# VectorE program tail: a block transpose of a query tile into the silu scratch after the last output adds

A Trainium2 kernel in raw Bass, reviewed for correctness before it was run.

## The reference

~~~python
import numpy as np
import jax
import jax.numpy as jnp
def _softmax(x, axis=-1):
    return jax.nn.softmax(x, axis=axis)
def _gelu(x):
    return jax.nn.gelu(x, approximate=True)
def _silu(x):
    return jax.nn.silu(x)
def _sigmoid(x):
    return jax.nn.sigmoid(x)
def _layernorm(x, axis=-1, eps=1e-05):
    m = jnp.mean(x, axis=axis, keepdims=True)
    v = jnp.var(x, axis=axis, keepdims=True)
    return (x - m) / jnp.sqrt(v + eps)
def _scatter_add(tgt, idx, src, axis=0):
    return tgt.at[idx].add(src)
def _segment_sum(src, seg, n):
    return jax.ops.segment_sum(src, seg, n)
kernel_name = 'mk_seq_preln_d1_jaxref_r4_29c9e0'
def setup_inputs(seed: int=0):
    np.random.seed(seed)
    _w = jnp.asarray
    def _L0_attn_setup():
        import jax, jax.numpy as jnp
        import numpy as np
        NUM_HEADS = 16
        def _l2_normalize_complex(z):
            n = jnp.sqrt(jnp.sum(jnp.abs(z) ** 2, axis=-1, keepdims=True))
            return z / n
        key = jax.random.key(seed)
        k1, k2, k3, k4 = jax.random.split(key, 4)
        B, S, D = (4, 1024, 512)
        scale = 1.0 / np.sqrt(D)
        return {'x': jax.random.normal(k1, (B, S, D), dtype=jnp.float32), 'W_q': jax.random.normal(k2, (D, D), dtype=jnp.float32) * scale, 'W_kv': jax.random.normal(k3, (D, D), dtype=jnp.float32) * scale, 'W_o': jax.random.normal(k4, (D, D), dtype=jnp.float32) * scale}
    _L0_attn_in = _L0_attn_setup()
    def _L0_ffn_setup():
        import jax, jax.numpy as jnp
        import numpy as np
        B, S, H, I = (1, 64, 512, 1536)
        def _quantized_matmul(x, w, scale):
            wq = w.astype(jnp.float8_e4m3fn).astype(x.dtype)
            y = jnp.einsum('bsi,io->bso', x, wq)
            return y * scale
        key = jax.random.key(seed)
        ks = jax.random.split(key, 7)
        return {'x': jax.random.normal(ks[0], (B, S, H), dtype=jnp.float32), 'gate_w': jax.random.normal(ks[1], (H, I), dtype=jnp.float32) * 0.02, 'up_w': jax.random.normal(ks[2], (H, I), dtype=jnp.float32) * 0.02, 'down_w': jax.random.normal(ks[3], (I, H), dtype=jnp.float32) * 0.02, 'gate_scale': jax.random.uniform(ks[4], (I,), dtype=jnp.float32, minval=0.5, maxval=1.5), 'up_scale': jax.random.uniform(ks[5], (I,), dtype=jnp.float32, minval=0.5, maxval=1.5), 'down_scale': jax.random.uniform(ks[6], (H,), dtype=jnp.float32, minval=0.5, maxval=1.5)}
    _L0_ffn_in = _L0_ffn_setup()
    _d = {'L0_attn_x': _L0_attn_in['x'], 'L0_attn_W_q': _L0_attn_in['W_q'], 'L0_attn_W_kv': _L0_attn_in['W_kv'], 'L0_attn_W_o': _L0_attn_in['W_o'], 'L0_ffn_gate_w': _L0_ffn_in['gate_w'], 'L0_ffn_up_w': _L0_ffn_in['up_w'], 'L0_ffn_down_w': _L0_ffn_in['down_w'], 'L0_ffn_gate_scale': _L0_ffn_in['gate_scale'], 'L0_ffn_up_scale': _L0_ffn_in['up_scale'], 'L0_ffn_down_scale': _L0_ffn_in['down_scale']}
    _x0 = _d['L0_attn_x']
    _d['L0_attn_x'] = jax.random.normal(jax.random.fold_in(jax.random.key(seed), 1), (4, 512, 512), dtype=_x0.dtype)
    del _x0
    return _d
def reference(L0_attn_x, L0_attn_W_q, L0_attn_W_kv, L0_attn_W_o, L0_ffn_gate_w, L0_ffn_up_w, L0_ffn_down_w, L0_ffn_gate_scale, L0_ffn_up_scale, L0_ffn_down_scale):
    def _L0_attn_ref(x, W_q, W_kv, W_o):
        import jax, jax.numpy as jnp
        import numpy as np
        NUM_HEADS = 16
        def _l2_normalize_complex(z):
            n = jnp.sqrt(jnp.sum(jnp.abs(z) ** 2, axis=-1, keepdims=True))
            return z / n
        B, S, D = x.shape
        H = NUM_HEADS
        hd = D // H
        q = (x @ W_q.T).reshape(B, S, H, hd)
        kv = (x @ W_kv.T).reshape(B, S, H, hd)
        qf = jnp.fft.fft(q, axis=-1)
        kvf = jnp.fft.fft(kv, axis=-1)
        qf = _l2_normalize_complex(qf)
        kvf = _l2_normalize_complex(kvf)
        kvf = jnp.cumsum(kvf, axis=1)
        qv = qf * kvf
        values_hat = jnp.fft.ifft(qv, axis=-1).real.astype(x.dtype)
        values_hat = values_hat.reshape(B, S, D)
        return values_hat @ W_o.T
    def _L0_ffn_ref(x, gate_w, up_w, down_w, gate_scale, up_scale, down_scale):
        import jax, jax.numpy as jnp
        import numpy as np
        B, S, H, I = (1, 64, 512, 1536)
        def _quantized_matmul(x, w, scale):
            wq = w.astype(jnp.float8_e4m3fn).astype(x.dtype)
            y = jnp.einsum('bsi,io->bso', x, wq)
            return y * scale
        gate = jax.nn.silu(_quantized_matmul(x, gate_w, gate_scale))
        up = _quantized_matmul(x, up_w, up_scale)
        fuse = gate * up
        return _quantized_matmul(fuse, down_w, down_scale)
    x = L0_attn_x
    x = x + _L0_attn_ref(_layernorm(x, axis=-1), L0_attn_W_q, L0_attn_W_kv, L0_attn_W_o)
    x = x + _L0_ffn_ref(_layernorm(x, axis=-1), L0_ffn_gate_w, L0_ffn_up_w, L0_ffn_down_w, L0_ffn_gate_scale, L0_ffn_up_scale, L0_ffn_down_scale)
    return x
_drawn_inputs = setup_inputs
def setup_inputs(seed=0):
    import zlib
    import numpy as np
    out = dict(_drawn_inputs(seed))
    spreads = {}
    factors = {}
    for name, (base, spread) in spreads.items():
        noise = np.random.default_rng([zlib.crc32(name.encode()), seed]).standard_normal(out[name].shape)
        drawn = base * np.exp(spread * noise) if base else spread * noise
        out[name] = jnp.asarray(drawn.astype(out[name].dtype))
    for name, factor in factors.items():
        out[name] = (out[name] * factor).astype(out[name].dtype)
    return out
~~~

## The kernel before

This version passed the check below.

Parts that the change does not touch are left out, as marked.

~~~python
import numpy as np
import concourse.bass as bass
from concourse import mybir
from contextlib import ExitStack
F32 = mybir.dt.float32
F32R = mybir.dt.float32r
F16 = mybir.dt.float16
F8 = mybir.dt.float8e4
ALU = mybir.AluOpType
ACT = mybir.ActivationFunctionType
AX = mybir.AxisListType
P = 128
NB = 4
NT = 4
KT = 4
D = 512
NI = 12
NH = 16
HD = 32
EPS = 1e-5
def constants():
    n = np.arange(HD)[:, None]
# ... lines 23 to 40 left out
NPR = 18
STAGE = (("n0", 0), ("n0", 1), ("x1", 0), ("x1", 1), ("g1", 0), ("g1", 1), ("g2", 0), ("g2", 1), ("e", 0),
         ("e", 1), ("e", 2), ("n1", 0), ("n1", 1), ("n1", 0), ("n1", 1), ("e", 0), ("e", 1), ("e", 2))
def tenancies():
    order = [("fold", w, k) for w in range(2) for k in range(KT)]
    order += [("qk", 0, t, w) for t in range(NT) for w in range(2)]
    order += [("wo", j) for j in range(KT)] + [("tri", 0, 0), ("tri", 0, 1)]
    order += [("pT", 0, 0), ("tri", 0, 2), ("tri", 0, 3), ("pT", 0, 1), ("o", 0, 0), ("pT", 0, 2), ("o", 0, 1),
              ("pT", 0, 3), ("o", 0, 2), ("o", 0, 3), ("hT", 0, 0), ("hT", 0, 1), ("qk", 1, 0, 0), ("hT", 0, 2),
              ("hT", 0, 3), ("qk", 1, 0, 1)]
    first = len(order)
    for b in range(1, NB):
        if b > 1:
            order += [("qk", b, 0, w) for w in range(2)]
        order += [("qk", b, t, w) for t in (1, 2, 3) for w in range(2)]
        order += [("tri", b, 0)]
        for t in range(NT):
# ... lines 58 to 68 left out
def build(nc, x, xT, w_q, w_kv, woT, gate_w, up_w, down_w, gs_d, us_d, ds_d, cst_d, cst2_d, out):
    ctx = ExitStack()
    with ctx:
        def sb(name, shape, dt):
            return ctx.enter_context(nc.sbuf_tensor(name, shape, dt))
        def sem(name):
            return ctx.enter_context(nc.semaphore(name))
# ... lines 76 to 81 left out
        xTs = sb("xTs", [P, 2, KT, 512], F32R)
        qk = sb("qk", [P, NT, 2, 512], F32)
        ks = sb("ks", [P, 2, NT, 512], F16)
        tu = sb("tu", [P, 2, 512], F32)
# ... lines 86 to 88 left out
        fu = sb("fu", [P, 2, 2, 512], F32R)
        sl = sb("sl", [P, 2, 512], F32)
        ff = sb("ff", [P, 2, 512], F32)
        ds = sb("ds", [P, 512], F32)
# ... lines 93 to 102 left out
        S = sb("S", [P, NT, 32], F32)
# ... lines 104 to 110 left out
        ident = cst[:, 128:256]
        cst2 = sl[:, :, :].rearrange("p a n -> p (a n)")[:, 0:384]
        inv = cst2[:, 0:128]
        stage = hT[:, 1, :, :, :].rearrange("p a k n -> p (a k n)").bitcast(F32).rearrange("p (s n) -> p s n", s=4)
# ... lines 115 to 117 left out
        def bank(name):
            return ctx.enter_context(nc.psum_tensor(name, [P, 512], F32))
        bd = [bank(f"bd{i}") for i in range(NT)]
        bg, bu = bank("bg"), bank("bu")
        ba = [bank("ba0"), bank("ba1")] + [bg, bu] + bd
        s_fold, s_qk, s_tri, s_pT, s_o, s_hT = (sem("pe_" + n) for n in ("fold", "qk", "tri", "pT", "o", "hT"))
        s_g, s_u, s_d, s_wohi, s_wolo = (sem("pe_" + n) for n in ("g", "u", "d", "wohi", "wolo"))
        a_cen, a_wf, a_x, a_sq, a_cp, a_ks, a_row = (sem("act_" + n) for n in ("cen", "wf", "x", "sq", "cp", "ks", "row"))
        a_pT, a_hT, a_silu, a_fu, a_wohi, a_wolo = (sem("act_" + n) for n in ("pT", "hT", "silu", "fu", "wohi", "wolo"))
        a_rt1, a_rt2, a_tr, a_minus, a_half = (sem("act_" + n) for n in ("rt1", "rt2", "tr", "minus", "half"))
        v_one, v_cen, v_cst, v_wf = (sem("dve_" + n) for n in ("one", "cen", "cst", "wf"))
        v_sum, v_mv1, v_n1, v_kn, v_qn, v_T, v_U = (sem("dve_" + n) for n in ("sum", "mv1", "n1", "kn", "qn", "T", "U"))
        v_pT, v_h, v_mv2, v_n2, v_hn, v_hT = (sem("dve_" + n) for n in ("pT", "h", "mv2", "n2", "hn", "hT"))
# ... lines 131 to 149 left out
        AT, BEFORE, LEAVES = tenancies()
# ... lines 151 to 171 left out
        def emptied(piece):
# ... lines 173 to 175 left out
            if kind == "wo":
                return a_wolo, at[0] + 1
            if kind == "qk":
                return a_cp, 8 * at[0] + 2 * at[1] + at[2] + 1
            return {"tri": v_U, "pT": v_pT, "o": v_h, "hT": v_hT}[kind], 4 * at[0] + at[1] + 1
# ... lines 181 to 185 left out
        T_OWN = [False, True, False, True] + [True] * 12
# ... lines 187 to 222 left out
        def pe_qk(e, b, t, w):
            i = AT["qk", b, t, w]
            vacant(e, ("qk", b, t, w))
            for k in range(KT):
                for part_x, part_w in ((0, 0), (0, 1), (1, 0)):
# ... lines 228 to 246 left out
        def pe_pT(e, b, t):
# ... lines 248 to 250 left out
            for j in range(KT):
                m = e.transpose(ba[i][:, P * j:P * j + P], qk[:, t, 0, P * j:P * j + P], ident)
            m.then_inc(s_pT, 1)
        def pe_o(e, b, t):
# ... lines 255 to 265 left out
        def pe_hT(e, b, t):
# ... lines 267 to 269 left out
            for k in range(KT):
                m = e.transpose(ba[i][:, P * k:P * k + P], qk[:, t, 1, P * k:P * k + P], ident)
            m.then_inc(s_hT, 1)
        def pe_wo_high(e, j):
            i = AT["wo", j]
# ... lines 275 to 491 left out
        def act_qk(e, b, t, w):
            n = 8 * b + 2 * t + w
            i = AT["qk", b, t, w]
            e.wait_ge(s_qk, n + 1)
            if n > 1:
# ... lines 497 to 500 left out
            if b > 0:
                if w == 0:
                    e.wait_ge(s_pT, 4 * (b - 1) + t + 1)
                else:
                    e.wait_ge(s_hT, 4 * (b - 1) + t + 1)
            e.activation(qk[:, t, w, :], ba[i][:, :], ACT.Copy).then_inc(a_cp, 1)
        def act_sqrt1(e, b, ts):
            g = slice(ts[0], ts[-1] + 1)
# ... lines 509 to 516 left out
        def act_ks(e, b, t):
# ... lines 518 to 523 left out
            elif b > 1:
                e.wait_ge(s_tri, 4 * (b - 1) + t + 1)
            e.activation(ks[:, 0, t, :], qk[:, t, 1, :], ACT.Copy).then_inc(a_ks, 1)
        def act_row(e, b, t):
            if b == 0 or t == NT - 1:
                return
            e.wait_ge(s_tri, 4 * b + t + 1)
            e.activation(qk[96:128, t, 1, :], ba[AT["tri", b, t]][96:128, :], ACT.Copy).then_inc(a_row, 1)
            e.wait_ge(a_row, 3 * (b - 1) + t + 1)
            e.dma_start(qk[0:1, t, 1, :], qk[127:128, t, 1, :]).then_inc(d_carry, 16)
        def act_pT(e, b, t):
            slot = pT_at(b, t)
# ... lines 536 to 541 left out
        def act_hT(e, b, t):
            src = ba[AT["hT", b, t]][:, :].rearrange("p (k n) -> p k n", k=KT)
            e.wait_ge(s_hT, 4 * b + t + 1)
            if t == 0:
                if b == 0:
# ... lines 547 to 553 left out
        def act_silu(e, n):
# ... lines 555 to 559 left out
            if n > 1:
                e.wait_ge(v_f, n - 1)
            e.activation(sl[:, n % 2, :], bg[:, :], ACT.Silu, scale=gs[:, i:i + 1]).then_inc(a_silu, 1)
        def act_fu(e, n):
            e.wait_ge(v_f, n + 1)
# ... lines 565 to 576 left out
        def act_first_root(e):
            e.wait_ge(v_one, 1)
            e.activation(Q[:, 0, 1:2], Q[:, 0, 0:1], ACT.Sqrt)
        def act_minus(e):
# ... lines 581 to 855 left out
        def dve_scale(e, b, t, w):
            e.wait_ge(v_n1, 8 * n1_of(b, t) + 8)
            e.wait_ge(a_cp, 8 * b + 2 * t + w + 1)
            e.tensor_tensor(split_heads(qk[:, t, w, :]), split_heads(qk[:, t, w, :]), head_scale(t, w),
                            ALU.mult).then_inc(v_kn if w else v_qn, 1)
        def dve_product(e, b, t):
            n = 4 * b + t
            bank_ = ba[AT["tri", b, t]]
            qn, own = qk[:, t, 0, :], T_OWN[n]
            buf = tu if own else ff
            T, U = buf[:, 0, :], buf[:, 1, :]
# ... lines 867 to 904 left out
        def dve_hn(e, b, t):
            e.wait_ge(v_n2, 5 * n1_of(b, t) + 5)
            e.wait_ge(p_ks, 4 * b + NT)
            e.tensor_scalar(qk[:, t, 1, :], h[:, b % 2, t, :], mv2[:, t, 0:1], E2[:, 4, t:t + 1], ALU.subtract,
                            ALU.mult).then_inc(v_hn, 1)
        def dve_hT(e, b, t):
# ... lines 911 to 914 left out
        def dve_f(e, n):
# ... lines 916 to 924 left out
            if i in (1, 2) and b > 0:
                e.wait_ge(p_out, 4 * (b - 1) + 2 + i)
            e.scalar_tensor_tensor(out=ff[:, n % 2, :], in0=bu[:, :], scalar=us[:, i:i + 1], in1=sl[:, n % 2, :],
                                   op0=ALU.mult, op1=ALU.mult).then_inc(v_f, 1)
        def dve_fu(e, n):
# ... lines 930 to 932 left out
        def y_at(b, t):
            if b == NB - 1:
                return ff[:, t, :] if t < 2 else sl[:, t - 2, :]
            return ff[:, (t + 1) % 2, :]
        def dve_scale_out(e, b, t):
# ... lines 938 to 946 left out
        def dve_one(e):
            e.memset(Q[:, 0, 0:1], 1.0).then_inc(v_one, 1)
        def dve_out(e, t):
            hh = h[:, (NB - 1) % 2, t, :]
# ... lines 951 to 1017 left out
            dve_product(e, 0, 2)
            dve_scale(e, 0, 3, 0)
            dve_stats1(e, 1, 0)
            dve_product(e, 0, 3)
            dve_o(e, 0, 1)
            dve_pT(e, 0, 2)
            dve_ln2_head(e, 0, [0, 1])
            dve_round(e, 3)
            dve_sum(e, 1, 0, 0)
            dve_pT(e, 0, 3)
            dve_ln2_tail(e, 0, [0, 1])
            dve_hn(e, 0, 0)
            dve_o(e, 0, 2)
            dve_round(e, 4)
            dve_sum(e, 1, 0, 1)
            dve_hn(e, 0, 1)
            dve_hT(e, 0, 0)
            dve_o(e, 0, 3)
            dve_hT(e, 0, 1)
            dve_ln2_head(e, 0, [2, 3])
            dve_ln2_tail(e, 0, [2, 3])
            dve_hn(e, 0, 2)
            dve_hn(e, 0, 3)
            dve_round(e, 5)
            dve_round(e, 6)
            dve_sum(e, 1, 1, 0)
            dve_sum(e, 1, 1, 1)
            dve_hT(e, 0, 2)
            dve_hT(e, 0, 3)
            dve_stats1(e, 1, 1)
            dve_stats1(e, 1, 2)
            dve_round(e, 7)
            dve_round(e, 8)
            dve_sum(e, 1, 2, 0)
            dve_sum(e, 1, 2, 1)
            dve_stats1(e, 1, 3)
            dve_f(e, 0)
            dve_sum(e, 1, 3, 0)
            dve_round(e, 9)
            dve_sum(e, 1, 3, 1)
            dve_fu(e, 0)
            dve_norm_head(e, 1, range(NT))
            dve_f(e, 1)
            dve_norm_tail(e, 1, range(NT))
            dve_scale(e, 1, 0, 1)
            dve_f(e, 2)
            dve_round(e, 10)
            dve_fu(e, 1)
            dve_f(e, 3)
            dve_scale(e, 1, 0, 0)
            dve_fu(e, 2)
            dve_scale(e, 1, 1, 0)
            dve_product(e, 1, 0)
            dve_scale(e, 1, 1, 1)
            dve_scale(e, 1, 2, 0)
            dve_f(e, 4)
            dve_round(e, 11)
            dve_fu(e, 3)
            dve_scale(e, 1, 2, 1)
            dve_f(e, 5)
            dve_product(e, 1, 1)
            dve_pT(e, 1, 0)
            dve_round(e, 12)
            dve_fu(e, 4)
            dve_fu(e, 5)
            dve_scale(e, 1, 3, 1)
            dve_o(e, 1, 0)
            dve_pT(e, 1, 1)
            dve_round(e, 13)
            dve_f(e, 6)
            dve_product(e, 1, 2)
            dve_o(e, 1, 1)
            dve_fu(e, 6)
            dve_f(e, 7)
            dve_pT(e, 1, 2)
            dve_scale(e, 1, 3, 0)
            dve_f(e, 8)
            dve_round(e, 14)
            dve_product(e, 1, 3)
            dve_fu(e, 7)
            dve_o(e, 1, 2)
            dve_round(e, 15)
            dve_pT(e, 1, 3)
            dve_f(e, 9)
            dve_round(e, 16)
            dve_fu(e, 8)
            dve_o(e, 1, 3)
            dve_ln2_head(e, 1, range(NT))
            dve_ln2_tail(e, 1, range(NT))
            dve_hn(e, 1, 0)
            dve_hn(e, 1, 1)
            dve_f(e, 10)
            dve_fu(e, 9)
            dve_hn(e, 1, 2)
            dve_hT(e, 1, 0)
            dve_fu(e, 10)
            dve_round(e, 17)
            dve_hn(e, 1, 3)
            dve_hT(e, 1, 1)
            dve_f(e, 11)
            dve_hT(e, 1, 2)
            dve_hT(e, 1, 3)
            dve_fu(e, 11)
            for b in range(1, NB):
                nxt = b + 1
                if nxt < NB:
                    dve_sum(e, nxt, 0, 0)
                dve_f(e, b * NI)
                dve_fu(e, b * NI)
                dve_scale_out(e, b - 1, 0)
                dve_scale_out(e, b - 1, 1)
                if nxt < NB:
                    dve_sum(e, nxt, 0, 1)
                    dve_sum(e, nxt, 1, 0)
                dve_scale_out(e, b - 1, 2)
                dve_scale_out(e, b - 1, 3)
                dve_f(e, b * NI + 1)
                if nxt < NB:
                    dve_stats1(e, nxt, 0)
                    dve_sum(e, nxt, 1, 1)
                    dve_stats1(e, nxt, 1)
                    dve_sum(e, nxt, 2, 0)
                dve_f(e, b * NI + 2)
                dve_fu(e, b * NI + 1)
                if nxt < NB:
                    dve_sum(e, nxt, 2, 1)
                dve_fu(e, b * NI + 2)
                if nxt < NB:
                    dve_stats1(e, nxt, 2)
                    dve_stats1(e, nxt, 3)
                    dve_sum(e, nxt, 3, 0)
                    dve_sum(e, nxt, 3, 1)
                    dve_norm_head(e, nxt, range(NT))
                dve_f(e, b * NI + 3)
                if nxt < NB:
                    dve_norm_tail(e, nxt, range(NT))
                    dve_scale(e, nxt, 0, 1)
                    dve_scale(e, nxt, 0, 0)
                dve_f(e, b * NI + 4)
                if nxt < NB:
                    dve_scale(e, nxt, 1, 0)
                    dve_scale(e, nxt, 1, 1)
                    dve_scale(e, nxt, 2, 0)
                dve_fu(e, b * NI + 3)
                if nxt < NB:
                    dve_product(e, nxt, 0)
                dve_f(e, b * NI + 5)
                dve_fu(e, b * NI + 4)
                if nxt < NB:
                    dve_pT(e, nxt, 0)
                    dve_product(e, nxt, 1)
                    dve_scale(e, nxt, 2, 1)
                dve_fu(e, b * NI + 5)
                dve_f(e, b * NI + 6)
                if nxt < NB:
                    dve_scale(e, nxt, 3, 1)
                    dve_scale(e, nxt, 3, 0)
                dve_fu(e, b * NI + 6)
                if nxt < NB:
                    dve_o(e, nxt, 0)
                    dve_pT(e, nxt, 1)
                    dve_product(e, nxt, 2)
                dve_f(e, b * NI + 7)
                dve_f(e, b * NI + 8)
                if nxt < NB:
                    dve_pT(e, nxt, 2)
                    dve_o(e, nxt, 1)
                    dve_product(e, nxt, 3)
                dve_fu(e, b * NI + 7)
                if nxt < NB:
                    dve_o(e, nxt, 2)
                dve_fu(e, b * NI + 8)
                if nxt < NB:
                    dve_pT(e, nxt, 3)
                dve_f(e, b * NI + 9)
                if nxt < NB:
                    dve_o(e, nxt, 3)
                    dve_ln2_head(e, nxt, range(NT))
                    dve_ln2_tail(e, nxt, range(NT))
                    dve_hn(e, nxt, 0)
                    dve_hn(e, nxt, 1)
                dve_f(e, b * NI + 10)
                if nxt < NB:
                    dve_hn(e, nxt, 2)
                dve_fu(e, b * NI + 9)
                dve_fu(e, b * NI + 10)
                if nxt < NB:
                    dve_hT(e, nxt, 0)
                dve_f(e, b * NI + 11)
                if nxt < NB:
                    dve_hn(e, nxt, 3)
                    dve_hT(e, nxt, 1)
                    dve_hT(e, nxt, 2)
                dve_fu(e, b * NI + 11)
                if nxt < NB:
                    dve_hT(e, nxt, 3)
            for t in range(NT):
                dve_scale_out(e, NB - 1, t)
            dve_out(e, 3)
            dve_out(e, 2)
        def pool_x(e, b, k):
            e.wait_ge(a_x, 4 * b + k + 1)
            e.tensor_tensor(xTs[:, 1, k, :], x_part(b, k), xTs[:, 0, k, :].bitcast(F32), ALU.subtract).then_inc(p_x, 1)
        def pool_ks(e, b, t):
            if b > 0 and t > 0:
                e.wait_ge(v_kn, 4 * b + t + 1)
                e.wait_ge(d_carry, 16 * (3 * (b - 1) + t))
                e.tensor_tensor(qk[0:1, t, 1, :], qk[0:1, t, 1, :], qk[0:1, t - 1, 1, :], ALU.add).then_inc(p_carry, 1)
            e.wait_ge(a_ks, 4 * b + t + 1)
            e.tensor_tensor(ks[:, 1, t, :], qk[:, t, 1, :], ks[:, 0, t, :], ALU.subtract).then_inc(p_ks, 1)
        def pool_product(e, b, t):
            n = 4 * b + t
            buf = tu if T_OWN[n] else ff
            qn = qk[:, t, 0, :]
            q_re, q_im = split_parts(qn)
            (t_re, t_im), (u_re, u_im) = split_parts(buf[:, 0, :]), split_parts(buf[:, 1, :])
            e.wait_ge(v_U, n + 1)
            e.tensor_tensor(q_re, t_re, t_im, ALU.subtract).then_inc(p_re, 1)
            e.tensor_tensor(q_im, u_re, u_im, ALU.add).then_inc(p_im, 1)
            e.wait_ge(p_re, n + 1)
            e.wait_ge(p_im, n + 1)
            e.tensor_copy(slot_0(qn), slot_0(buf[:, 0, :])).then_inc(p_z, 1)
        def pool_out(e, b, t):
            hh = h[:, b % 2, t, :]
            e.wait_ge(v_y, 4 * b + t + 1)
            e.tensor_tensor(hh, y_at(b, t), hh, ALU.add).then_inc(p_out, 1)
        def gpsimd_program(e):
            pool_x(e, 0, 0)
            pool_x(e, 0, 1)
            pool_x(e, 0, 2)
            pool_x(e, 0, 3)
            pool_ks(e, 0, 0)
            pool_ks(e, 0, 1)
            pool_product(e, 0, 0)
            pool_x(e, 1, 0)
            pool_product(e, 0, 1)
            pool_ks(e, 0, 2)
            pool_ks(e, 0, 3)
            pool_x(e, 1, 1)
            pool_x(e, 1, 2)
            pool_product(e, 0, 2)
            pool_x(e, 1, 3)
            pool_product(e, 0, 3)
            pool_ks(e, 1, 0)
            pool_ks(e, 1, 1)
            pool_product(e, 1, 0)
            pool_x(e, 2, 0)
            pool_product(e, 1, 1)
            pool_ks(e, 1, 2)
            pool_x(e, 2, 1)
            pool_product(e, 1, 2)
            pool_ks(e, 1, 3)
            pool_x(e, 2, 2)
            pool_product(e, 1, 3)
            pool_x(e, 2, 3)
            for b in range(1, NB):
                nxt = b + 1
                pool_out(e, b - 1, 0)
                pool_out(e, b - 1, 1)
                pool_out(e, b - 1, 2)
                pool_out(e, b - 1, 3)
                if nxt < NB:
                    pool_ks(e, nxt, 0)
                    pool_ks(e, nxt, 1)
                    pool_product(e, nxt, 0)
                if b + 2 < NB:
                    pool_x(e, b + 2, 0)
                if nxt < NB:
                    pool_product(e, nxt, 1)
                    pool_ks(e, nxt, 2)
                    pool_product(e, nxt, 2)
                    pool_ks(e, nxt, 3)
                    pool_product(e, nxt, 3)
                if b + 2 < NB:
                    pool_x(e, b + 2, 1)
                    pool_x(e, b + 2, 2)
                    pool_x(e, b + 2, 3)
            pool_out(e, NB - 1, 0)
            pool_out(e, NB - 1, 1)
        def sp_xT(e, b, k):
            src = xT[P * k:P * k + P, D * b:D * b + D]
            if b == 0:
                e.dma_start(h[:, 1, k, :], src).then_inc(d_x1[k], 16)
                return
            if b > 1 or k > 1:
                was = (b, k - 2) if k > 1 else (b - 1, k + 2)
                e.wait_ge(a_x, 4 * was[0] + was[1] + 1)
                e.wait_ge(*x_low_done(*was))
            e.dma_start(xTr[:, k % 2, :], src).then_inc(d_xtr[k % 2], 16)
        def sp_x(e, b, t):
            if b == 1:
                e.wait_ge(*rounded(2 + t // 2))
            elif b > 1:
                e.wait_ge(d_o[b % 2][t], 16 * (b // 2))
            e.dma_start(h[:, b % 2, t, :], x[D * b + P * t:D * b + P * t + P, :]).then_inc(d_x[b % 2][t], 16)
        def sp_weights(e, n):
            before = stage_before(n)
            if before is not None:
                e.wait_ge(*rounded(before))
            elif STAGE[n][0] == "n0":
                e.wait_ge(s_fold, 4)
            elif STAGE[n][0] == "g2":
                e.wait_ge(s_wohi, KT)
            elif STAGE[n][0] == "g1":
                e.wait_ge(s_fold, 8)
            elif STAGE[n][0] == "x1":
                for k in (2 * n - 4, 2 * n - 3):
                    e.wait_ge(a_x, k + 1)
                    e.wait_ge(*x_low_done(0, k))
            e.dma_start(stage_at(n), pairs[n][0].rearrange("(k p) n -> p k n", p=P)).then_inc(d_w[n], 16)
        def sp_out(e, b, t):
            if b == NB - 1 and t > 1:
                e.wait_ge(v_out, 4 - t)
            else:
                e.wait_ge(p_out, 4 * b + t + 1)
            e.dma_start(out[D * b + P * t:D * b + P * t + P, :], h[:, b % 2, t, :]).then_inc(d_o[b % 2][t], 16)
        def sp_raw(e, w, f):
            e.dma_start(raw[w][:, f, :], (w_q, w_kv)[w][P * f:P * f + P, :]).then_inc(d_raw[w][f], 16)
        def sp_cst(e):
            e.dma_start(cst[:, :], cst_d).then_inc(d_cst, 16)
        def sp_cst2(e):
            e.dma_start(cst2, cst2_d).then_inc(d_cst2, 16)
        def sp_wo(e):
            e.dma_start(woR, woT.rearrange("(f p) n -> p f n", p=P)).then_inc(d_wo, 16)
        def sp_scales(e):
            e.dma_start(gs[:, :], gs_d).then_inc(d_sc, 16)
            e.dma_start(us[:, :], us_d).then_inc(d_sc, 16)
            e.dma_start(ds[:, :], ds_d.rearrange("(a n) -> a n", a=1).broadcast_to([P, D])).then_inc(d_sc, 16)
        def sync_program(e):
            sp_raw(e, 0, 0)
            sp_cst(e)
            sp_raw(e, 0, 1)
            sp_raw(e, 0, 2)
            sp_raw(e, 0, 3)
            sp_raw(e, 1, 0)
            sp_raw(e, 1, 1)
            sp_raw(e, 1, 2)
            sp_xT(e, 0, 0)
            sp_raw(e, 1, 3)
            sp_xT(e, 0, 1)
            sp_cst2(e)
            sp_xT(e, 0, 2)
            sp_xT(e, 0, 3)
            sp_x(e, 0, 1)
            sp_weights(e, 0)
            sp_weights(e, 1)
            sp_xT(e, 1, 0)
            sp_x(e, 0, 0)
            sp_xT(e, 1, 1)
            sp_weights(e, 2)
            sp_x(e, 0, 3)
            sp_weights(e, 3)
            sp_weights(e, 8)
            sp_x(e, 0, 2)
            sp_x(e, 1, 0)
            sp_weights(e, 11)
            sp_weights(e, 9)
            sp_scales(e)
            sp_wo(e)
            sp_xT(e, 1, 2)
            sp_weights(e, 4)
            sp_xT(e, 1, 3)
            sp_weights(e, 5)
            sp_xT(e, 2, 0)
            sp_weights(e, 12)
            sp_weights(e, 10)
            sp_xT(e, 2, 1)
            sp_x(e, 1, 1)
            sp_x(e, 1, 3)
            sp_x(e, 1, 2)
            sp_weights(e, 7)
            sp_weights(e, 6)
            sp_weights(e, 16)
            sp_weights(e, 13)
            sp_xT(e, 2, 2)
            sp_weights(e, 14)
            sp_xT(e, 2, 3)
            sp_weights(e, 15)
            sp_weights(e, 17)
            for b in range(1, NB):
                nxt = b + 1
                sp_out(e, b - 1, 2)
                sp_out(e, b - 1, 0)
                if nxt < NB:
                    sp_x(e, nxt, 0)
                sp_out(e, b - 1, 1)
                if b + 2 < NB:
                    sp_xT(e, b + 2, 0)
                if nxt < NB:
                    sp_x(e, nxt, 2)
                    sp_x(e, nxt, 1)
                sp_out(e, b - 1, 3)
                if b + 2 < NB:
                    sp_xT(e, b + 2, 1)
                if nxt < NB:
                    sp_x(e, nxt, 3)
                if b + 2 < NB:
                    sp_xT(e, b + 2, 3)
                    sp_xT(e, b + 2, 2)
            for t in (0, 1, 3, 2):
                sp_out(e, NB - 1, t)
# ... lines 1419 to 1437 left out
def kernel(L0_attn_x, L0_attn_W_q, L0_attn_W_kv, L0_attn_W_o, L0_ffn_gate_w, L0_ffn_up_w, L0_ffn_down_w,
# ... lines 1439 to 1459 left out
    args = [nc.dram_tensor(n + "_dram", a.shape, mybir.dt.from_np(a.dtype), kind="ExternalInput").ap()
            for n, a in arrays.items()]
    out = nc.dram_tensor("out_dram", (NB * D, D), F32, kind="ExternalOutput").ap()
# ... lines 1463 to 1466 left out
~~~

## The change

After the last residual adds of the final batch, the Vector program waits until PE has finished all sixteen layer-norm transposes. It then runs one VectorE transpose of the finished query tile `qk[:, 0, 0, :]` into the free half `sl[:, 0, :]`. The result goes to scratch only and completion is counted on the existing semaphore `v_one`. The output path is meant to stay exactly as it was.

~~~diff
--- before.py
+++ after.py
@@ -1214,8 +1214,10 @@
             for t in range(NT):
                 dve_scale_out(e, NB - 1, t)
             dve_out(e, 3)
             dve_out(e, 2)
+            e.wait_ge(s_hT, 16)
+            e.transpose(sl[:, 0, :], qk[:, 0, 0, :]).then_inc(v_one, 1)
         def pool_x(e, b, k):
             e.wait_ge(a_x, 4 * b + k + 1)
             e.tensor_tensor(xTs[:, 1, k, :], x_part(b, k), xTs[:, 0, k, :].bitcast(F32), ALU.subtract).then_inc(p_x, 1)
         def pool_ks(e, b, t):
~~~

## The check

The check is the build for the chip, then a run in the instruction-level simulator with its race detector on. The run must end, and the outputs must be finite and agree with the reference within bounds. The ways it can end:

A. it passes
B. a data race: two accesses to the same memory (SBUF, PSUM or DRAM) that nothing orders, a PSUM bank conflict among them
C. a semaphore race: a wait that different increments can meet, or an increment or clear that is not ordered with a wait and can change what the wait sees
D. deadlock or hang: instructions wait on each other for ever, whether the build finds the cycle, the simulator stops, or the run times out
E. NaN or inf turns up in an output or on the way
F. wrong values: finite, but they differ from the reference by more than the check allows
G. a read of memory that was never written or still holds another tile's data, or an access out of bounds
H. the build refuses the kernel: no space, an operand or instruction that the hardware rules do not allow, or a check of the builder such as low-precision accumulation
I. the chip stops the program with an error

## The review, before the run

**Same-engine reuse of `sl[:, 0, :]`.** This is the riskiest point. For the last batch `y_at` returns `sl[:, t - 2, :]` for t = 2, so `sl[:, 0, :]` holds y for row tile 2. `dve_scale_out(e, NB - 1, 2)` writes it and `dve_out(e, 2)` consumes it. The transpose is issued after `dve_out(e, 2)`, so it overwrites the tile only after its reader in program order.

Both instructions are on VectorE, and no semaphore separates that read from the new write. This is a write after a read on an in-order engine. The Trainium skill's VectorE page says the next operation does not start until the pipe has emptied. The same-engine hazard it measures is read after write, which is not the case here. The earlier write by `dve_scale_out` must already have been waited for by `dve_out`, since that one reads the result; its waits are in left-out lines.

**Other readers of `sl`.**
- Pool handles only `pool_out(e, NB - 1, 0)` and `pool_out(e, NB - 1, 1)`, which read `ff[:, 0]` and `ff[:, 1]`.
- ACT's last write to `sl[:, 0]` is `act_silu` for n = 46. `dve_f(46)` consumes it long before the down-projection that y depends on.
- The `cst2` alias on `sl` belongs to start-up.
- `sp_out` for t = 2 waits on `v_out` and reads `h`, not `sl`, so a late overwrite cannot reach DRAM.

**The source `qk[:, 0, 0, :]`.** Its last writers for b = 3 are `act_qk`, `dve_scale` and the three Pool operations in `pool_product(e, 3, 0)`, ending with `p_z`. PE reads it in `pe_pT(3, 0)`, which must follow Pool's product, and PE reaches `pe_hT` for batch 3 later. The new `e.wait_ge(s_hT, 16)` therefore orders Pool's writes before this read through PE.

No batch 4 exists to rewrite the tile. `dve_hn`, `act_row` and the carry DMA touch only w = 1. Another reader running alongside is harmless. All 512 columns were written by `act_qk`, so no unwritten bytes are read.

**Counts.** `pe_hT` increments `s_hT` once per (b, t), so 4 × 4 = 16. The threshold equals the final total and is reached without anything from the end of the Vector program. `act_hT` already needs the same maximum, `4 * b + t + 1` = 16. PE cannot be waiting for the transpose, because nothing waits for its increment. No cycle appears.

**`v_one`.** It goes from 1 to 2. The only visible wait is `e.wait_ge(v_one, 1)` in `act_first_root`. By name and operands that is ACT's start-up root, and `dve_one` meets it. ACT must get past it before the work that leads to the sixteenth `s_hT`, so the second increment is ordered after the wait. Both increments come from one engine, and no threshold of 2 is visible.

**Operand rules.** Both operands are F32 [128, 512] in SBUF, starting at partition 0. The Trainium skill's VectorE page describes this transpose as independent 32×32 blocks from SBUF to SBUF. 128 and 512 are both multiples of 32, giving 4 × 16 blocks. There is one tensor input, so the two-input quadrant hazard does not arise. Source and destination are separate tensors. The skill's timing example is bf16, so acceptance of a 4-byte dtype by the builder rests on less evidence.

**Numerics.** The operation only moves finite data into scratch that nobody reads. The values in `out` are unchanged.

The place that deserves least trust is the transpose call itself: fp32 acceptance by the builder, then the unsemaphored reuse of `sl[:, 0, :]` if the detector wants explicit ordering even within one engine.

Chances: A 82%, B 6%, C 2%, D 1%, E 1%, F 1%, G 1%, H 5%, I 1%.

Forecast: A

## The result

The version failed with a data race.

~~~text
RaceCondition: Single-core race (core 0)
WRITE(sl) without proper synchronization with prior op READ(sl) which is DVE instruction #488, but this WRITE is only synchronized with DVE instructions through #486.
Prior Instruction I-4516 : DVE TensorTensor wait:S[dve_y]>=15 out=[dt.float32@h_set+3072:[[4096, 128], [1, 512]]] in=[dt.float32@sl_set:[[1024, 128], [1, 512]], dt.float32@h_set+3072:[[4096, 128], [1, 512]]] op=AluOpType.add  update:S[dve_out]++1
Current Instruction I-4518 : DVE StreamTranspose wait:S[pe_hT]>=16 out=[dt.float32@sl_set:[[1024, 128], [1, 512]]] in=[dt.float32@qk_set:[[4096, 128], [1, 512]]]  update:S[dve_one]++1
~~~

## Why

**The fault.** The added line `e.transpose(sl[:, 0, :], qk[:, 0, 0, :]).then_inc(v_one, 1)` writes `sl[:, 0, :]`. Just before it, `dve_out(e, 2)` reads the same bytes, and no semaphore tells the transpose that this read has finished.

**Which read it is.** For the last batch, `y_at` returns `sl[:, t - 2, :]` when t is not below 2. So y for t = 2 is `sl[:, 0, :]`.

The prior instruction in the message waits for `S[dve_y]>=15`. That equals 4·3 + 2 + 1, the count for b = 3, t = 2. It writes at `h_set+3072`. With a row of 4096, half 1 and tile 2 start at 2048 + 1024 = 3072, which is `h[:, 1, 2, :]`. It adds `sl_set` and that tile and bumps `dve_out`. This is `dve_out(e, 2)`.

The current instruction is a DVE `StreamTranspose` with out at the start of `sl_set`, all 512 columns. The two accesses overlap completely.

**Why the wait does not help.** The only added wait is `e.wait_ge(s_hT, 16)`. PE raises `s_hT` after transposing `qk[:, t, 1, :]`, the layer-norm result of `dve_hn`. For batch 3, the `dve_hn` calls come in the b = 2 trip of the last Vector loop. All the feed-forward work of batch 3, the four `dve_scale_out` calls and both `dve_out` calls come after them. So `s_hT` = 16 says nothing about the end of the Vector program.

The message says the write is synchronized with DVE only through #486, and the read is #488. If each of these calls is one numbered instruction, the final four `dve_scale_out` end at #486, with `dve_out(e, 3)` at #487 and `dve_out(e, 2)` at #488. A wait on `dve_y` up to 16 in `dve_out(e, 3)` would explain a horizon of #486. That numbering is a reading of the message; the bodies are left out.

Issue order on VectorE did not count as order for this pair. The message puts the write after the DVE instructions through #486, although the read at #488 was issued before it.

**Repair.** No repair is shown. The smallest one is to add `e.wait_ge(v_out, 2)` before the transpose; not run.

- The message shows `dve_out(e, 2)` performing `S[dve_out]++1`. `sp_out` waits for `v_out` at `4 - t`, which is 1 for t = 3 and 2 for t = 2, so two increments in that order are expected.
- Both are issued before the transpose, so the wait cannot block on later code.
- It orders the write after the read, so it is a real cure of the ordering and does not merely hide it.

Deleting the two added lines also removes the race and returns to the version that passed. Nothing reads the transposed result in the code shown.

**What has no part in it.** The message prints the source `qk[:, 0, 0, :]` as the transpose's input, but the conflict it names is on `sl`; the `s_hT` wait is aimed at the source side. The increment of `v_one` is not in the complaint either. The DMA that stores row tile 2 reads `h`, not `sl`.

**Not settled.** The message reports one fault. Whether the checker would object to the second increment of `v_one`, or to anything else in the added lines, is not shown. The result does show that the instruction got through to the run, so its fp32 operands were not refused before that.

## On a chip

Harm on a chip is not shown, and neither is safety; it may be that only the checker objects. The Trainium skill's VectorE page measures stale data for a same-engine read after an unwaited write; here a write follows a read, which it does not measure, and it describes a pipe flush between operations while noting that an instruction that is not held can start earlier. If the transpose did overtake the read, `dve_out(e, 2)` would add wrong values into the last batch's row tile 2 of `out`.

## The review in hindsight

The review found the exact pair of accesses and put it first, then closed it with the step "This is a write after a read on an in-order engine." It assumed that program order on VectorE satisfies the race detector, and drew that from how the hardware pipe behaves. The check asks a different question: whether a semaphore wait or an explicit drain orders the two accesses.

It came back to the doubt at the end ("if the detector wants explicit ordering even within one engine") but gave B 6% and forecast A. The cause was named and the letter was wrong.

The printed code already pointed the other way. `dve_scale` waits on `v_n1` and `dve_hn` on `v_n2`, both Vector semaphores waited for by Vector. `pool_product` waits on its own `p_re` and `p_im` before its `tensor_copy`. As printed, these waits appear to guard data just written rather than a write after a read, so they hint that issue order is not relied on but do not prove it for this case. With `v_out` available as the matching count and no wait on it, the gap was visible.

The points about `qk`, the reachable threshold of 16 and the absence of a cycle are not contradicted by the message.

## What to carry to other kernels

When an instruction is added that reuses a scratch buffer, find the last reader of those bytes and the wait that proves it finished, even when the reader runs on the same engine. The race detector here did not accept issue order on VectorE as order for a write after a read. A wait on another engine's count covers that engine's counted work and what that engine had waited for before it; it does not order Vector work that came later. Look at whether the kernel already waits on its own engine's semaphores, and for which kind of dependence: that is a hint of what the check expects.
